# A change to a kernel

A Trainium2 kernel in Tile for eight cores. Each change is traced through the code before it is run; then its result is given, and at the end why.

## The inputs

From the reference program:

~~~python
kernel_name = 'mk_xattn_ffn_d1_seqx_r4_a95911'
~~~

The reference program's inputs, by name, type and shape, before any split over the cores:

~~~text
x: bfloat16 [32, 100, 256]
ctx_1024: bfloat16 [32, 361, 256]
mask_1x1xSxS2_fk1: bfloat16 [1, 1, 100, 361]
L0_xattn_WQ: bfloat16 [16, 256, 64]
L0_xattn_WK: bfloat16 [16, 256, 64]
L0_xattn_WV: bfloat16 [16, 256, 64]
L0_xattn_WO: bfloat16 [1024, 256]
L0_ffn_W1: bfloat16 [1024, 256]
L0_ffn_b1: bfloat16 [1024]
L0_ffn_W2: bfloat16 [256, 1024]
L0_ffn_b2: bfloat16 [256]
~~~

## The kernel

This version passes the check below. Lines that stand in the diff are not repeated here, as marked.

~~~python
import concourse.bass as bass
import concourse.tile as tile
from concourse import mybir
# ... lines 4 to 305 stand in the diff
~~~

## The check

Each version is built for the chip and then run in the instruction-level simulator with its race detector on. The run must end, and the outputs must be finite and agree with the reference within bounds. A version can fail by a data race, a semaphore race, a deadlock, NaN or inf, wrong values, a read of memory that it has not written, or a refusal by the build. The simulator fills memory that was never written with NaN and refuses most reads of bytes that still belong to an earlier tile. Tile gives a tile its slot at its first write; tiles of one tag take their slots in the order in which the code first writes them, while other ready work may be reordered; a deadlock over slots is found when the kernel is built. The race detector takes semaphore waits and drains, with what follows from them, as order. Queue order serves between TensorE's matmuls and transposes, except in the row-tile case below; on another engine it does not order a compute instruction's write after an earlier compute instruction's read, whatever the distance. It also counts as data races, when nothing orders them, two engines on one PSUM bank and 32-partition quadrant, reads included; two matmuls from different row tiles of one tiling mode into one bank and quadrant; and two Pool instructions in which different Q7 cores both read or both write the same 16 partitions, the cores being counted from each operand's start partition. A wait on an engine's compute instruction covers its earlier compute instructions. Most reads of SBUF or PSUM bytes last written under another tensor's name are refused, padding included.

## Change 1, to the kernel above

~~~diff
--- before.py
+++ after.py
@@ -4,302 +4,381 @@
 from concourse.kernels.custom_comms.mesh import tile_mesh_allgather_device
 BF = mybir.dt.bfloat16
 F32 = mybir.dt.float32
+I16 = mybir.dt.int16
 I8 = mybir.dt.int8
 ALU = mybir.AluOpType
 ACT = mybir.ActivationFunctionType
 AX = mybir.AxisListType
-MAGIC = 12582912.0
 NEG = -1.0e9
 GROUPS = [list(range(8))]
 NB, T, D, H, S = 4, 100, 256, 16, 361
 S0 = 256
 SL = S - S0
+RP = 116
 def input_shard_spec():
-    b = (("core_a", "core_b", "hbm"), None, None)
-    return {"x": b, "ctx_1024": b}
+    m = ("core_a", "core_b", "hbm")
+    return {"x": (m, None, None), "ctx_1024": (m, None, None),
+            "L0_ffn_W1": (m, None), "L0_ffn_W2": (None, m)}
 def kernel(tc, ins, outs):
     nc = tc.nc
     x, ctx, mask = ins["x"], ins["ctx_1024"], ins["mask_1x1xSxS2_fk1"]
     WQ, WK, WV, WO = (ins["L0_xattn_" + k] for k in ("WQ", "WK", "WV", "WO"))
     W1, b1, W2, b2 = (ins["L0_ffn_" + k] for k in ("W1", "b1", "W2", "b2"))
     out = outs[0]
+    V, G, A_, P_ = nc.vector, nc.gpsimd, nc.scalar, nc.tensor
     with (
         tc.sbuf_pool(name="c", bufs=1) as cp,
         tc.sbuf_pool(name="w", bufs=2) as wp,
         tc.psum_pool(name="ps", bufs=2) as pp,
     ):
+        ct = cp.tile([SL, NB, D], BF, name="ct")
+        nc.sync.dma_start(out=ct[:], in_=ctx[:, S0:S, :].rearrange("b s d -> s b d"))
         xin = cp.tile([T, NB, D], BF, name="xin")
-        nc.sync.dma_start(out=xin[:], in_=x.rearrange("b t d -> t b d"))
-        ct = cp.tile([SL, NB, D], BF, name="ct")
-        nc.scalar.dma_start(out=ct[:], in_=ctx[:, S0:S, :].rearrange("b s d -> s b d"))
+        nc.scalar.dma_start(out=xin[:], in_=x.rearrange("b t d -> t b d"))
+        mfull = cp.tile([RP, S], BF, name="mfull")
+        G.memset(mfull[96:112], 0.0)
         wk = cp.tile([128, 2, H, 64], BF, name="wk")
-        for c in range(2):
-            nc.sync.dma_start(out=wk[:, c], in_=WK.rearrange("h (p c) k -> c p h k", c=2)[c])
         wq = cp.tile([128, 2, H, 64], BF, name="wq")
-        for c in range(2):
-            nc.scalar.dma_start(out=wq[:, c], in_=WQ.rearrange("h (p c) k -> c p h k", c=2)[c])
-        mk = cp.tile([T, 4, SL], BF, name="mk")
-        nc.sync.dma_start(out=mk[:], in_=mask[0, 0, :, S0:S].unsqueeze(1).broadcast_to([T, 4, SL]))
-        lt = cp.tile([T + H, H, SL], BF, name="lt")
-        nc.gpsimd.memset(lt[0:H], 1.0)
-        nc.gpsimd.affine_select(out=lt[0:H], in_=lt[0:H], pattern=[[-1, H], [0, SL]],
-                                compare_op=ALU.is_equal, fill=0.0, base=0, channel_multiplier=1)
-        nc.scalar.dma_start(out=lt[H:H + T], in_=mask[0, 0, :, S0:S].unsqueeze(1).broadcast_to([T, H, SL]))
         wv = cp.tile([128, H, 2, 64], BF, name="wv")
-        nc.sync.dma_start(out=wv[:], in_=WV.rearrange("h (p c) k -> p h c k", c=2))
-        w1 = cp.tile([128, 8, D], BF, name="w1")
-        nc.scalar.dma_start(out=w1[:], in_=W1.rearrange("(p c) d -> p c d", c=8))
-        w2 = cp.tile([128, 2, 1024], BF, name="w2")
+        def load_half(hh):
+            hs = slice(8 * hh, 8 * hh + 8)
+            for c in range(2):
+                nc.sync.dma_start(out=wk[:, c, hs], in_=WK[hs].rearrange("h (p c) k -> c p h k", c=2)[c])
+            for c in range(2):
+                nc.sync.dma_start(out=wq[:, c, hs], in_=WQ[hs].rearrange("h (p c) k -> c p h k", c=2)[c])
+            if hh == 0:
+                nc.sync.dma_start(out=mfull[0:96], in_=mask[0, 0, 0:96])
+                nc.sync.dma_start(out=mfull[112:116], in_=mask[0, 0, 96:100])
+            nc.sync.dma_start(out=wv[:, hs], in_=WV[hs].rearrange("h (p c) k -> p h c k", c=2))
+        load_half(0)
+        w1 = cp.tile([128, D], BF, name="w1")
+        nc.sync.dma_start(out=w1[:], in_=W1[:, :])
+        w2 = cp.tile([128, 2, 128], BF, name="w2")
         nc.sync.dma_start(out=w2[:], in_=W2.rearrange("(c p) h -> p c h", c=2))
+        b1t = cp.tile([8, 128], BF, name="b1t")
+        nc.sync.dma_start(out=b1t[:], in_=b1[:].rearrange("(r p) -> r p", r=8))
+        load_half(1)
         wo = cp.tile([128, 8, D], BF, name="wo")
-        nc.scalar.dma_start(out=wo[:], in_=WO.rearrange("(c p) d -> p c d", c=8))
-        b1t = cp.tile([128, 8], BF, name="b1t")
-        nc.sync.dma_start(out=b1t[:], in_=b1[:].rearrange("(p c) -> p c", c=8))
+        nc.sync.dma_start(out=wo[:], in_=WO.rearrange("(c p) d -> p c d", c=8))
         b2t = cp.tile([T, D], BF, name="b2t")
         nc.sync.dma_start(out=b2t[:], in_=b2[:].unsqueeze(0).broadcast_to([T, D]))
+        def eye(ap, cols, fill, base):
+            G.affine_select(out=ap, in_=ap, pattern=[[-1, cols]], compare_op=ALU.not_equal, fill=fill,
+                            base=base, channel_multiplier=1)
         ident = cp.tile([128, 128], BF, name="ident")
-        nc.gpsimd.memset(ident[:], 0.0)
-        nc.gpsimd.affine_select(out=ident[:], in_=ident[:], pattern=[[-1, 128]],
-                                compare_op=ALU.not_equal, fill=1.0, base=0, channel_multiplier=1)
+        G.memset(ident[:], 0.0)
+        eye(ident[:], 128, 1.0, 0)
+        Rc = cp.tile([RP, T], BF, name="Rc")
+        G.memset(Rc[:], 0.0)
+        eye(Rc[:, 0:96], 96, NEG, 0)
+        eye(Rc[:, 96:100], 4, NEG, -112)
+        NR = 3
+        R = [cp.tile([RP, T], BF, name="R%d" % i) for i in range(NR)]
+        nm = [cp.tile([T, 104], BF, name="nm%d" % i) for i in range(NR)]
+        for i in range(NR):
+            G.tensor_copy(out=R[i][:], in_=Rc[:])
+            G.memset(nm[i][:], 0.0)
+        Vt = cp.tile([SL, NB, H, 65], BF, name="Vt")
+        G.memset(Vt[:, :, :, 64:65], 1.0)
+        lt = cp.tile([RP, 8, SL], BF, name="lt")
+        ones1 = cp.tile([1, 128], F32, name="ones1")
+        G.memset(ones1[:], 1.0)
+        mhalf = cp.tile([128, 4], F32, name="mhalf")
+        G.memset(mhalf[:], -0.5)
         identf = cp.tile([128, 128], F32, name="identf")
-        nc.gpsimd.memset(identf[:], 0.0)
-        nc.gpsimd.affine_select(out=identf[:], in_=identf[:], pattern=[[-1, 128]],
-                                compare_op=ALU.not_equal, fill=1.0, base=0, channel_multiplier=1)
-        cI = cp.tile([T, T], BF, name="cI")
-        nc.gpsimd.memset(cI[:], 0.0)
-        nc.gpsimd.affine_select(out=cI[:], in_=cI[:], pattern=[[-1, T]],
-                                compare_op=ALU.not_equal, fill=NEG, base=0, channel_multiplier=1)
-        R = cp.tile([T + H, NB, T], BF, name="R")
-        nc.gpsimd.memset(R[:], 0.0)
-        nc.gpsimd.affine_select(out=R[:], in_=R[:], pattern=[[0, NB], [-1, T]],
-                                compare_op=ALU.not_equal, fill=NEG, base=-H, channel_multiplier=1)
-        mhalf = cp.tile([128, 4], F32, name="mhalf")
-        nc.gpsimd.memset(mhalf[:], -0.5)
-        ones1 = cp.tile([1, 128], F32, name="ones1")
-        nc.gpsimd.memset(ones1[:], 1.0)
-        V = cp.tile([SL, NB, H, 65], BF, name="V")
-        nc.gpsimd.memset(V[:, :, :, 64:65], 1.0)
+        G.tensor_copy(out=identf[:], in_=ident[:])
         def ln_stats(src, b, mv):
             st = wp.tile([T, 6], F32, tag="st", name="st")
-            nc.vector.bn_stats(out=st[:], in_=src[:, b, :])
-            nc.vector.bn_aggr(out=mv[:, b, :], in_=st[:])
-        def rstd_of(mv, name):
-            ve = cp.tile([T, 4], F32, name=name + "ve")
-            rs = cp.tile([T, 4], F32, name=name)
-            nc.vector.tensor_scalar(out=ve[:], in0=mv[:, :, 1], scalar1=1e-5, scalar2=None, op0=ALU.add)
-            nc.gpsimd.tensor_tensor(out=rs[:], in0=ve[:], in1=mhalf[:T], op=ALU.pow)
-            return rs
+            V.bn_stats(out=st[:], in_=src[:, b, :])
+            V.bn_aggr(out=mv[:, b, :], in_=st[:])
+        ctT = cp.tile([128, 2, NB, SL], BF, name="ctT")
+        xnT = cp.tile([128, 2, NB, T], BF, name="xnT")
+        for c in range(2):
+            p = pp.tile([128, NB, SL + 1], BF, tag="m", name="pt")
+            for b in range(NB):
+                P_.transpose(p[:, b, :SL], ct[:, b, c::2], ident[:SL, :SL])
+            A_.copy(out=ctT[:, c], in_=p[:, :, :SL])
         mv1 = cp.tile([T, NB, 2], F32, name="mv1")
         for b in range(NB):
             ln_stats(xin, b, mv1)
-        rs1 = rstd_of(mv1, "rs1")
+        rs1 = cp.tile([T, NB], F32, name="rs1")
+        V.tensor_scalar(out=rs1[:], in0=mv1[:, :, 1], scalar1=1e-5, scalar2=None, op0=ALU.add)
+        G.tensor_tensor(out=rs1[:], in0=rs1[:], in1=mhalf[:T], op=ALU.pow)
         xn = cp.tile([T, NB, D], BF, name="xn")
         for b in range(NB):
-            nc.vector.tensor_scalar(out=xn[:, b, :], in0=xin[:, b, :], scalar1=mv1[:, b, 0:1],
-                                    scalar2=rs1[:, b:b + 1], op0=ALU.subtract, op1=ALU.mult)
-        xnT = cp.tile([128, 2, NB, T], BF, name="xnT")
-        ctT = cp.tile([128, 2, NB, SL], BF, name="ctT")
-        for c in range(2):
-            p = pp.tile([128, NB, SL + 1], BF, tag="m", name="pt")
-            for b in range(NB):
-                nc.tensor.transpose(p[:, b, :SL], ct[:, b, c::2], ident[:SL, :SL])
-            nc.vector.tensor_copy(out=ctT[:, c], in_=p[:, :, :SL])
+            V.tensor_scalar(out=xn[:, b, :], in0=xin[:, b, :], scalar1=mv1[:, b, 0:1],
+                            scalar2=rs1[:, b:b + 1], op0=ALU.subtract, op1=ALU.mult)
+        KT = cp.tile([128, 8, NB, SL], BF, name="KT")
+        QT = cp.tile([128, 8, NB, T], BF, name="QT")
+        def projK(hp):
+            p = pp.tile([128, NB, SL], F32, tag="m", name="pk")
+            for c in range(2):
+                P_.matmul(p[:], lhsT=wk[:, c, 2 * hp:2 * hp + 2, :], rhs=ctT[:, c], start=c == 0, stop=c == 1)
+            A_.copy(out=KT[:, hp], in_=p[:])
+        def projQ(hp):
+            p = pp.tile([128, NB, T], F32, tag="m", name="pq")
+            for c in range(2):
+                P_.matmul(p[:], lhsT=wq[:, c, 2 * hp:2 * hp + 2, :], rhs=xnT[:, c], start=c == 0, stop=c == 1)
+            V.tensor_scalar(out=QT[:, hp], in0=p[:], scalar1=0.125, scalar2=None, op0=ALU.mult)
+        def projV(hh, b):
+            p = pp.tile([SL, 8, 64], F32, tag="m", name="pv")
+            for c in range(2):
+                P_.matmul(p[:], lhsT=ctT[:, c, b, :], rhs=wv[:, 8 * hh:8 * hh + 8, c, :], start=c == 0, stop=c == 1)
+            A_.copy(out=Vt[:, b, 8 * hh:8 * hh + 8, 0:64], in_=p[:])
+        for hp in range(2):
+            projK(hp)
         for c in range(2):
             p = pp.tile([128, NB, T], BF, tag="m", name="pt")
             for b in range(NB):
-                nc.tensor.transpose(p[:, b, :], xn[:, b, c::2], ident[:T, :T])
-            nc.vector.tensor_copy(out=xnT[:, c], in_=p[:])
-        KT = cp.tile([128, 8, NB, SL], BF, name="KT")
-        QT = cp.tile([128, 8, NB, T], BF, name="QT")
-        for hp in range(8):
-            p = pp.tile([128, NB, SL], F32, tag="m", name="pk")
-            for c in range(2):
-                nc.tensor.matmul(p[:], lhsT=wk[:, c, 2 * hp:2 * hp + 2, :], rhs=ctT[:, c], start=c == 0, stop=c == 1)
-            nc.scalar.copy(out=KT[:, hp], in_=p[:])
-            p = pp.tile([128, NB, T], F32, tag="m", name="pq")
-            for c in range(2):
-                nc.tensor.matmul(p[:], lhsT=wq[:, c, 2 * hp:2 * hp + 2, :], rhs=xnT[:, c], start=c == 0, stop=c == 1)
-            nc.vector.tensor_scalar(out=QT[:, hp], in0=p[:], scalar1=0.125, scalar2=None, op0=ALU.mult)
+                P_.transpose(p[:, b, :], xn[:, b, c::2], ident[:T, :T])
+            V.tensor_copy(out=xnT[:, c], in_=p[:])
+        V.tensor_copy(out=lt[:], in_=mfull[:, S0:S].unsqueeze(1).broadcast_to([RP, 8, SL]))
+        G.affine_select(out=lt[96:112], in_=lt[96:112], pattern=[[-1, 8], [0, SL]],
+                        compare_op=ALU.not_equal, fill=1.0, base=0, channel_multiplier=1)
+        for hp in range(4):
+            if hp >= 2:
+                projK(hp)
+            projQ(hp)
+        AT = cp.tile([128, 8, NB, T], BF, name="AT")
         x2 = cp.tile([T, NB, D], F32, name="x2")
+        x2b = cp.tile([T, NB, D], F32, name="x2b")
+        mv2 = cp.tile([T, NB, 2], F32, name="mv2")
         mx2 = cp.tile([T, NB, 2], F32, name="mx2")
-        mv2 = cp.tile([T, NB, 2], F32, name="mv2")
-        for b in range(NB):
-            for hh in range(2):
-                p = pp.tile([SL, 8, 64], F32, tag="m", name="pv")
-                for c in range(2):
-                    nc.tensor.matmul(p[:], lhsT=ctT[:, c, b, :], rhs=wv[:, 8 * hh:8 * hh + 8, c, :], start=c == 0, stop=c == 1)
-                nc.scalar.copy(out=V[:, b, 8 * hh:8 * hh + 8, 0:64], in_=p[:])
-            nm = wp.tile([T, H], BF, tag="nm", name="nm")
-            for u in range(2):
-                sp = pp.tile([T, 2, 512], F32, tag="s", bufs=1, name="sp")
+        units = [(hh, b) for hh in range(2) for b in range(NB)]
+        PTs, As = {}, {}
+        def scores(u):
+            hh, b = units[u]
+            sp = pp.tile([T, 2, 512], F32, tag="s", bufs=1, name="sp")
+            for e in range(2):
+                P_.matmul(sp[:, e, :4 * SL], lhsT=Rc[:], rhs=lt[:, 0:4, :], start=True, stop=False)
+            for j in range(4):
                 for e in range(2):
-                    nc.tensor.matmul(sp[:, e, :4 * SL], lhsT=cI[:], rhs=mk[:], start=True, stop=False)
-                for j in range(4):
-                    for e in range(2):
-                        hp = 4 * u + j
-                        nc.tensor.matmul(sp[:, e, j * SL:(j + 1) * SL], lhsT=QT[64 * e:64 * e + 64, hp, b, :],
-                                         rhs=KT[64 * e:64 * e + 64, hp, b, :], start=False, stop=j == 3)
-                nc.vector.tensor_reduce(out=nm[:, 8 * u:8 * u + 8].rearrange("t (j e) -> t e j", e=2),
-                                        in_=sp[:, :, :4 * SL].rearrange("t e (j s) -> t e j s", j=4),
-                                        axis=AX.X, op=ALU.max, negate=True)
-            pm = pp.tile([H, T], BF, tag="m", name="pm")
-            nc.tensor.transpose(pm[:], nm[:], ident[:T, :T])
-            nc.vector.tensor_copy(out=R[0:H, b, :], in_=pm[:])
-            A = wp.tile([T, H, 64], BF, tag="A", name="A")
-            for u in range(2):
-                tp = pp.tile([SL, 2, 512], F32, tag="st", bufs=1, name="tp")
-                for j in range(4):
-                    for e in range(2):
-                        h = 8 * u + 2 * j + e
-                        nc.tensor.matmul(tp[:, e, j * T:(j + 1) * T], lhsT=lt[:, h, :], rhs=R[:, b, :],
-                                         start=j == 0, stop=False)
-                for j in range(4):
-                    for e in range(2):
-                        hp = 4 * u + j
-                        nc.tensor.matmul(tp[:, e, j * T:(j + 1) * T], lhsT=KT[64 * e:64 * e + 64, hp, b, :],
-                                         rhs=QT[64 * e:64 * e + 64, hp, b, :], start=False, stop=j == 3)
-                PT = wp.tile([SL, 4, 2, T], BF, tag="PT", name="PT")
-                nc.scalar.activation(out=PT[:].rearrange("s j e t -> s e j t"),
-                                     in_=tp[:, :, :4 * T].rearrange("s e (j t) -> s e j t", j=4), func=ACT.Exp)
-                for g in range(2):
-                    ap = pp.tile([T, 4, 65], F32, tag="av", name="ap")
-                    for i in range(4):
-                        h = 8 * u + 4 * g + i
-                        nc.tensor.matmul(ap[:, i, :], lhsT=PT[:, 2 * g + i // 2, i % 2, :], rhs=V[:, b, h, :], start=i == 0, stop=i == 3)
-                    rc = wp.tile([T, 4, 1], F32, tag="rc", name="rc")
-                    nc.vector.reciprocal(out=rc[:], in_=ap[:, :, 64:65])
-                    nc.vector.tensor_tensor(out=A[:, 8 * u + 4 * g:8 * u + 4 * g + 4, :], in0=ap[:, :, 0:64],
-                                            in1=rc[:].broadcast_to([T, 4, 64]), op=ALU.mult)
-            pA = pp.tile([128, 8, T], BF, tag="m", name="pA")
-            for hp in range(8):
-                nc.tensor.transpose(pA[:, hp, :], A[:, 2 * hp:2 * hp + 2, :], ident[:T, :T])
-            AT = wp.tile([128, 8, T], BF, tag="AT", name="AT")
-            nc.vector.tensor_copy(out=AT[:], in_=pA[:])
+                    hp = 4 * hh + j
+                    P_.matmul(sp[:, e, j * SL:(j + 1) * SL], lhsT=QT[64 * e:64 * e + 64, hp, b, :],
+                              rhs=KT[64 * e:64 * e + 64, hp, b, :], start=False, stop=j == 3)
+            V.tensor_reduce(out=nm[u % NR][:, 96:104].rearrange("t (j e) -> t e j", e=2),
+                            in_=sp[:, :, :4 * SL].rearrange("t e (j s) -> t e j s", j=4),
+                            axis=AX.X, op=ALU.max, negate=True)
+        def maxT(u):
+            pm = pp.tile([104, T], BF, tag="m", name="pm")
+            P_.transpose(pm[:], nm[u % NR][:], ident[:T, :T])
+            V.tensor_copy(out=R[u % NR][96:104], in_=pm[96:104])
+        def probs(u):
+            hh, b = units[u]
+            tp = pp.tile([SL, 2, 512], F32, tag="st", bufs=1, name="tp")
+            for j in range(4):
+                for e in range(2):
+                    P_.matmul(tp[:, e, j * T:(j + 1) * T], lhsT=lt[:, 2 * j + e, :], rhs=R[u % NR][:],
+                              start=j == 0, stop=False)
+            for j in range(4):
+                for e in range(2):
+                    hp = 4 * hh + j
+                    P_.matmul(tp[:, e, j * T:(j + 1) * T], lhsT=KT[64 * e:64 * e + 64, hp, b, :],
+                              rhs=QT[64 * e:64 * e + 64, hp, b, :], start=False, stop=j == 3)
+            PT = wp.tile([SL, 4, 2, T], BF, tag="PT", name="PT")
+            A_.activation(out=PT[:].rearrange("s j e t -> s e j t"),
+                          in_=tp[:, :, :4 * T].rearrange("s e (j t) -> s e j t", j=4), func=ACT.Exp)
+            PTs[u] = PT
+        def av(u):
+            hh, b = units[u]
+            PT = PTs.pop(u)
+            ap = pp.tile([T, 2, 512], F32, tag="av", bufs=1, name="ap")
+            for g in range(2):
+                for i in range(4):
+                    P_.matmul(ap[:, g, i * 65:(i + 1) * 65], lhsT=PT[:, 2 * g + i // 2, i % 2, :],
+                              rhs=Vt[:, b, 8 * hh + 4 * g + i, :], start=i == 0, stop=i == 3)
+            v = ap[:, :, 0:260].rearrange("t g (i k) -> t g i k", k=65)
+            rc = wp.tile([T, 2, 4, 1], F32, tag="rc", name="rc")
+            V.reciprocal(out=rc[:], in_=v[:, :, :, 64:65])
+            A = wp.tile([T, 2, 4, 64], BF, tag="A", name="A")
+            V.tensor_tensor(out=A[:], in0=v[:, :, :, 0:64], in1=rc[:].broadcast_to([T, 2, 4, 64]), op=ALU.mult)
+            As[u] = A
+        def aT(u):
+            hh, b = units[u]
+            A = As.pop(u)
+            pA = pp.tile([128, 4, T], BF, tag="m", name="pA")
+            Af = A[:].rearrange("t g i k -> t (g i k)")
+            for hp in range(4):
+                P_.transpose(pA[:, hp, :], Af[:, 128 * hp:128 * hp + 128], ident[:T, :T])
+            A_.copy(out=AT[:, 4 * hh:4 * hh + 4, b, :], in_=pA[:])
+        def after(b):
+            V.tensor_tensor(out=x2[:, b, :], in0=POS.pop(b)[:], in1=xin[:, b, :], op=ALU.add)
+            ln_stats(x2, b, mv2)
+            V.tensor_reduce(out=mx2[:, b, 0:1], in_=x2[:, b, :], axis=AX.X, op=ALU.max)
+            V.tensor_reduce(out=mx2[:, b, 1:2], in_=x2[:, b, :], axis=AX.X, op=ALU.min)
+        POS = {}
+        def wout(b):
             po = pp.tile([T, D], F32, tag="m", name="po")
             for hp in range(8):
-                nc.tensor.matmul(po[:], lhsT=AT[:, hp, :], rhs=wo[:, hp, :], start=hp == 0, stop=hp == 7)
-            nc.vector.tensor_tensor(out=x2[:, b, :], in0=po[:], in1=xin[:, b, :], op=ALU.add)
-            ln_stats(x2, b, mv2)
-            nc.vector.tensor_reduce(out=mx2[:, b, 0:1], in_=x2[:, b, :], axis=AX.X, op=ALU.max)
-            nc.vector.tensor_reduce(out=mx2[:, b, 1:2], in_=x2[:, b, :], axis=AX.X, op=ALU.min)
-        def wabsmax(w, name):
-            am = cp.tile([128, 1], F32, name=name)
-            nc.vector.tensor_reduce(out=am[:], in_=w, axis=AX.XY, op=ALU.max, apply_absolute_value=True)
-            return am
-        am1, am2 = wabsmax(w1[:], "am1"), wabsmax(w2[:], "am2")
-        pw = pp.tile([1, 2, 128], F32, tag="m", name="pw")
-        nc.tensor.transpose(pw[:, 0, :], am1[:], identf[:])
-        nc.tensor.transpose(pw[:, 1, :], am2[:], identf[:])
-        sw = cp.tile([1, 4], F32, name="sw")
-        nc.vector.tensor_reduce(out=sw[:, 0:2], in_=pw[:], axis=AX.X, op=ALU.max)
-        nc.vector.tensor_scalar(out=sw[:, 0:2], in0=sw[:, 0:2], scalar1=1.0 / 127.0, scalar2=1e-8, op0=ALU.mult, op1=ALU.max)
-        nc.vector.reciprocal(out=sw[:, 2:4], in_=sw[:, 0:2])
-        pb = pp.tile([128, 4], F32, tag="m", name="pb")
-        nc.tensor.matmul(pb[:], lhsT=ones1[:], rhs=sw[:], start=True, stop=True)
+                P_.matmul(po[:], lhsT=AT[:, hp, b, :], rhs=wo[:, hp, :], start=hp == 0, stop=hp == 7)
+            POS[b] = po
+            after(b)
+        def wmax():
+            am = cp.tile([128, 2], F32, name="am")
+            V.tensor_reduce(out=am[:, 0:1], in_=w1[:], axis=AX.X, op=ALU.max, apply_absolute_value=True)
+            V.tensor_reduce(out=am[:, 1:2], in_=w2[:], axis=AX.XY, op=ALU.max, apply_absolute_value=True)
+            pw = pp.tile([1, 2, 128], F32, tag="m", name="pw")
+            for k in range(2):
+                P_.transpose(pw[:, k, :], am[:, k:k + 1], identf[:])
+            wm = cp.tile([1, 2], F32, name="wm")
+            V.tensor_reduce(out=wm[:], in_=pw[:], axis=AX.X, op=ALU.max)
+            wev = cp.tile([1, 8, 2], F32, name="wev")
+            tile_mesh_allgather_device(tc, wev[:], wm[:], "R p f -> S p R f", replica_groups=GROUPS)
+            return wev
+        wmine = cp.tile([128, 512], BF, name="wmine")
+        wall = cp.tile([128, 8, 512], BF, name="wall")
         swb = cp.tile([128, 4], F32, name="swb")
-        nc.vector.tensor_copy(out=swb[:], in_=pb[:])
-        w1q = cp.tile([128, 8, D], BF, name="w1q")
-        w2q = cp.tile([128, 2, 1024], BF, name="w2q")
-        wtmp = cp.tile([128, 2, 2048], F32, name="wtmp")
-        for i, (w, wqt) in enumerate(((w1, w1q), (w2, w2q))):
-            wf = w[:].rearrange("p a b -> p (a b)")
-            nc.gpsimd.tensor_scalar(out=wtmp[:, i], in0=wf, scalar1=swb[:, 2 + i:3 + i], scalar2=MAGIC, op0=ALU.mult, op1=ALU.add)
-            nc.gpsimd.tensor_scalar(out=wqt[:].rearrange("p a b -> p (a b)"), in0=wtmp[:, i], scalar1=-MAGIC, scalar2=1.0, op0=ALU.add, op1=ALU.mult)
-        w1T = cp.tile([128, 2, 8, 128], BF, name="w1T")
-        w2T = cp.tile([128, 8, 2, 128], BF, name="w2T")
-        for dc in range(2):
-            p = pp.tile([128, 8, 128], BF, tag="m", name="pt1")
-            for c in range(8):
-                nc.tensor.transpose(p[:, c, :], w1q[:, c, dc * 128:(dc + 1) * 128], ident[:])
-            nc.vector.tensor_copy(out=w1T[:, dc], in_=p[:])
-        for cc in range(2):
-            p = pp.tile([128, 4, 2, 128], BF, tag="m", name="pt2")
-            for c in range(4):
-                for dc in range(2):
-                    nc.tensor.transpose(p[:, c, dc, :], w2q[:, dc, cc * 4 + c::8], ident[:])
-            nc.vector.tensor_copy(out=w2T[:, cc * 4:cc * 4 + 4], in_=p[:])
+        b1f = cp.tile([128, 8], F32, name="b1f")
+        def wquant(wev):
+            pb = pp.tile([128, 8, 2], F32, tag="m", name="pb")
+            P_.matmul(pb[:], lhsT=ones1[:], rhs=wev[:], start=True, stop=True)
+            V.tensor_reduce(out=swb[:, 0:2], in_=pb[:].rearrange("p r f -> p f r"), axis=AX.X, op=ALU.max)
+            V.tensor_scalar(out=swb[:, 0:2], in0=swb[:, 0:2], scalar1=1.0 / 127.0, scalar2=1e-8, op0=ALU.mult, op1=ALU.max)
+            V.reciprocal(out=swb[:, 2:4], in_=swb[:, 0:2])
+            w8 = cp.tile([128, 512], I8, name="w8")
+            wb = cp.tile([128, 512], BF, name="wb")
+            V.tensor_scalar(out=w8[:, 0:256], in0=w1[:], scalar1=swb[:, 2:3], scalar2=None, op0=ALU.mult)
+            V.tensor_scalar(out=w8[:, 256:512], in0=w2[:].rearrange("p c h -> p (c h)"), scalar1=swb[:, 3:4], scalar2=None, op0=ALU.mult)
+            G.tensor_copy(out=wb[:], in_=w8[:])
+            return wb
+        def wtrans(wb):
+            p = pp.tile([128, 4, 128], BF, tag="m", name="pwt")
+            for k in range(4):
+                P_.transpose(p[:, k, :], wb[:, 128 * k:128 * k + 128], ident[:])
+            V.tensor_copy(out=wmine[:], in_=p[:].rearrange("p k h -> p (k h)"))
+            tile_mesh_allgather_device(tc, wall[:], wmine[:], "R p f -> S p R f", replica_groups=GROUPS)
+            p = pp.tile([128, 8], BF, tag="m", name="pb1")
+            P_.transpose(p[:], b1t[:], ident[:8, :8])
+            V.tensor_copy(out=b1f[:], in_=p[:])
+        NU = len(units)
+        st = {}
+        scores(0)
+        for i in range(NU + 1):
+            if i < NU:
+                maxT(i)
+            if i + 1 < NU:
+                scores(i + 1)
+            if i >= 1:
+                av(i - 1)
+            if i < NU:
+                probs(i)
+            if i < NU:
+                projV(*units[i])
+            if i < 4:
+                projK(4 + i)
+                if i == 0:
+                    st["wev"] = wmax()
+                projQ(4 + i)
+            if i == 3:
+                st["wb"] = wquant(st["wev"])
+            if i == 4:
+                wtrans(st["wb"])
+            if i >= 1:
+                aT(i - 1)
+                if i >= 5:
+                    wout(units[i - 1][1])
         def exchange(pk, n, name):
             pt = pp.tile([1, 2, 128], F32, tag="m", name=name + "pt")
             for k in range(2):
-                nc.tensor.transpose(pt[:, k, :n], pk[:, k:k + 1], identf[:n, :n])
+                P_.transpose(pt[:, k, :n], pk[:, k:k + 1], identf[:n, :n])
             mine = cp.tile([1, 2], F32, name=name + "mine")
-            nc.vector.tensor_reduce(out=mine[:], in_=pt[:, :, :n], axis=AX.X, op=ALU.max)
+            V.tensor_reduce(out=mine[:], in_=pt[:, :, :n], axis=AX.X, op=ALU.max)
             every = cp.tile([1, 8, 2], F32, name=name + "every")
             tile_mesh_allgather_device(tc, every[:], mine[:], "R p f -> S p R f", replica_groups=GROUPS)
-            g = cp.tile([1, 2], F32, name=name + "g")
-            nc.vector.tensor_reduce(out=g[:], in_=every[:].rearrange("p r f -> p f r"), axis=AX.X, op=ALU.max)
-            q = cp.tile([1, 4], F32, name=name + "q")
-            nc.vector.tensor_tensor(out=q[:, 0:1], in0=g[:, 0:1], in1=g[:, 1:2], op=ALU.add)
-            nc.vector.tensor_scalar(out=q[:, 0:1], in0=q[:, 0:1], scalar1=1.0 / 255.0, scalar2=1e-8, op0=ALU.mult, op1=ALU.max)
-            nc.vector.reciprocal(out=q[:, 1:2], in_=q[:, 0:1])
-            nc.vector.tensor_scalar(out=q[:, 2:3], in0=g[:, 1:2], scalar1=q[:, 1:2], scalar2=MAGIC, op0=ALU.mult, op1=ALU.add)
-            nc.vector.tensor_scalar(out=q[:, 2:3], in0=q[:, 2:3], scalar1=-(MAGIC + 128.0), scalar2=-128.0, op0=ALU.add, op1=ALU.max)
-            nc.vector.tensor_scalar(out=q[:, 2:3], in0=q[:, 2:3], scalar1=127.0, scalar2=None, op0=ALU.min)
-            pq = pp.tile([128, 4], F32, tag="m", name=name + "pq")
-            nc.tensor.matmul(pq[:, 0:3], lhsT=ones1[:], rhs=q[:, 0:3], start=True, stop=True)
-            qb = cp.tile([128, 4], F32, name=name + "qb")
-            nc.vector.tensor_copy(out=qb[:, 0:3], in_=pq[:, 0:3])
-            return qb
-        rs2 = rstd_of(mv2, "rs2")
+            pq = pp.tile([128, 8, 2], F32, tag="m", name=name + "pq")
+            P_.matmul(pq[:], lhsT=ones1[:], rhs=every[:], start=True, stop=True)
+            g = cp.tile([128, 2], F32, name=name + "g")
+            V.tensor_reduce(out=g[:], in_=pq[:].rearrange("p r f -> p f r"), axis=AX.X, op=ALU.max)
+            q = cp.tile([128, 4], F32, name=name + "q")
+            V.tensor_tensor(out=q[:, 0:1], in0=g[:, 0:1], in1=g[:, 1:2], op=ALU.add)
+            V.tensor_scalar(out=q[:, 0:1], in0=q[:, 0:1], scalar1=1.0 / 255.0, scalar2=1e-8, op0=ALU.mult, op1=ALU.max)
+            V.reciprocal(out=q[:, 1:2], in_=q[:, 0:1])
+            return g, q
+        def limits(g, q, name):
+            r = cp.tile([128, 1], I16, name=name + "r")
+            V.tensor_scalar(out=r[:], in0=g[:, 1:2], scalar1=q[:, 1:2], scalar2=255.0, op0=ALU.mult, op1=ALU.min)
+            V.tensor_scalar(out=q[:, 2:3], in0=r[:], scalar1=0.0, scalar2=-1.0, op0=ALU.max, op1=ALU.mult)
+            V.tensor_scalar(out=q[:, 3:4], in0=q[:, 2:3], scalar1=255.0, scalar2=None, op0=ALU.add)
+        AB = cp.tile([T, 2, NB], F32, name="AB")
+        V.tensor_scalar(out=AB[:, 0], in0=mv2[:, :, 1], scalar1=1e-5, scalar2=None, op0=ALU.add)
+        G.tensor_tensor(out=AB[:, 0], in0=AB[:, 0], in1=mhalf[:T], op=ALU.pow)
         lm = cp.tile([T, 2, NB], F32, name="lm")
         for k in range(2):
-            nc.vector.tensor_tensor(out=lm[:, k, :], in0=mx2[:, :, k], in1=mv2[:, :, 0], op=ALU.subtract)
-            nc.vector.tensor_tensor(out=lm[:, k, :], in0=lm[:, k, :], in1=rs2[:], op=ALU.mult)
+            V.tensor_tensor(out=lm[:, k, :], in0=mx2[:, :, k], in1=mv2[:, :, 0], op=ALU.subtract)
+        V.tensor_tensor(out=lm[:], in0=lm[:], in1=AB[:, 0].unsqueeze(1).broadcast_to([T, 2, NB]), op=ALU.mult)
         pk1 = cp.tile([T, 2], F32, name="pk1")
-        nc.vector.tensor_reduce(out=pk1[:, 0:1], in_=lm[:, 0, :], axis=AX.X, op=ALU.max)
-        nc.vector.tensor_reduce(out=pk1[:, 1:2], in_=lm[:, 1, :], axis=AX.X, op=ALU.min, negate=True)
-        q1 = exchange(pk1, T, "e1")
-        A1 = cp.tile([T, 4], F32, name="A1")
-        B1 = cp.tile([T, 4], F32, name="B1")
-        nc.vector.tensor_scalar(out=A1[:], in0=rs2[:], scalar1=q1[:T, 1:2], scalar2=None, op0=ALU.mult)
-        nc.vector.tensor_tensor(out=B1[:], in0=mv2[:, :, 0], in1=A1[:], op=ALU.mult)
-        nc.vector.tensor_scalar(out=B1[:], in0=B1[:], scalar1=-1.0, scalar2=q1[:T, 2:3], op0=ALU.mult, op1=ALU.add)
-        s1 = cp.tile([128, 1], F32, name="s1")
-        nc.vector.tensor_tensor(out=s1[:], in0=q1[:, 0:1], in1=swb[:, 0:1], op=ALU.mult)
-        b1f = cp.tile([128, 8], F32, name="b1f")
-        nc.gpsimd.tensor_copy(out=b1f[:], in_=b1t[:])
-        q8 = cp.tile([T, NB, D], I8, name="q8")
+        V.tensor_reduce(out=pk1[:, 0:1], in_=lm[:, 0, :], axis=AX.X, op=ALU.max)
+        V.tensor_reduce(out=pk1[:, 1:2], in_=lm[:, 1, :], axis=AX.X, op=ALU.min, negate=True)
+        V.scalar_tensor_tensor(out=AB[:, 1], in0=mv2[:, :, 0], scalar=-1.0, in1=AB[:, 0], op0=ALU.mult, op1=ALU.mult)
+        gl = cp.tile([1, 1], F32, name="gl")
+        A_.activation(out=gl[:], in_=ones1[:, 0:1], func=ACT.Gelu)
+        g1, q1 = exchange(pk1, T, "e1")
+        ABq = cp.tile([T, 2, NB], F32, name="ABq")
+        V.tensor_scalar(out=ABq[:], in0=AB[:], scalar1=q1[:T, 1:2], scalar2=None, op0=ALU.mult)
+        r1 = cp.tile([T, NB, D], I16, name="r1")
         u1 = cp.tile([T, NB, D], BF, name="u1")
         for b in range(NB):
-            nc.vector.tensor_scalar(out=q8[:, b, :], in0=x2[:, b, :], scalar1=A1[:, b:b + 1], scalar2=B1[:, b:b + 1],
-                                    op0=ALU.mult, op1=ALU.add)
-            nc.vector.tensor_scalar(out=u1[:, b, :], in0=q8[:, b, :], scalar1=q1[:T, 2:3], scalar2=None, op0=ALU.subtract)
-        x2b = cp.tile([T, NB, D], F32, name="x2b")
-        nc.gpsimd.tensor_tensor(out=x2b[:], in0=x2[:], in1=b2t[:].unsqueeze(1).broadcast_to([T, NB, D]), op=ALU.add)
+            if b % 2 == 0:
+                V.tensor_scalar(out=r1[:, b, :], in0=x2[:, b, :], scalar1=ABq[:, 0, b:b + 1], scalar2=ABq[:, 1, b:b + 1],
+                                op0=ALU.mult, op1=ALU.add)
+            else:
+                A_.activation(out=r1[:, b, :], in_=x2[:, b, :], func=ACT.Identity, scale=ABq[:, 0, b:b + 1], bias=ABq[:, 1, b:b + 1])
+            if b == 0:
+                limits(g1, q1, "e1")
+            V.tensor_scalar(out=u1[:, b, :], in0=r1[:, b, :], scalar1=q1[:T, 2:3], scalar2=q1[:T, 3:4], op0=ALU.max, op1=ALU.min)
+        s1 = cp.tile([128, 1], F32, name="s1")
+        V.tensor_tensor(out=s1[:], in0=q1[:, 0:1], in1=swb[:, 0:1], op=ALU.mult)
+        for b in range(NB):
+            G.tensor_tensor(out=x2b[:, b], in0=x2[:, b], in1=b2t[:], op=ALU.add)
         uT = cp.tile([128, 2, NB, T], BF, name="uT")
         for c in range(2):
             p = pp.tile([128, NB, T], BF, tag="m", name="pt")
             for b in range(NB):
-                nc.tensor.transpose(p[:, b, :], u1[:, b, c * 128:(c + 1) * 128], ident[:T, :T])
-            nc.vector.tensor_copy(out=uT[:, c], in_=p[:])
-        hT = cp.tile([128, 8, NB, T], F32, name="hT")
-        hm = cp.tile([128, 2, 8], F32, name="hm")
+                P_.transpose(p[:, b, :], u1[:, b, c * 128:(c + 1) * 128], ident[:T, :T])
+            (V.tensor_copy, A_.copy)[c](out=uT[:, c], in_=p[:])
+        hT = cp.tile([128, 8, NB * T], BF, name="hT")
+        hm = cp.tile([128, 2, NB * T], BF, name="hm")
         for c in range(8):
-            p = pp.tile([128, NB, T], F32, tag="m", name="ph")
+            p = pp.tile([128, NB * T], F32, tag="av" if c % 2 else "m", bufs=1 if c % 2 else 2, name="ph")
             for k in range(2):
-                nc.tensor.matmul(p[:], lhsT=w1T[:, k, c, :], rhs=uT[:, k], start=k == 0, stop=k == 1)
-            nc.scalar.activation(out=hT[:, c], in_=p[:], func=ACT.Gelu, scale=s1[:], bias=b1f[:, c:c + 1])
-            nc.vector.tensor_reduce(out=hm[:, 0, c:c + 1], in_=hT[:, c], axis=AX.XY, op=ALU.max)
-            nc.vector.tensor_reduce(out=hm[:, 1, c:c + 1], in_=hT[:, c], axis=AX.XY, op=ALU.min)
+                P_.matmul(p[:], lhsT=wall[:, c, 128 * k:128 * k + 128], rhs=uT[:, k], start=k == 0, stop=k == 1)
+            A_.activation(out=hT[:, c], in_=p[:], func=ACT.Gelu, scale=s1[:], bias=b1f[:, c:c + 1])
+            if c >= 1:
+                for k, op in enumerate((ALU.max, ALU.min)):
+                    V.tensor_tensor(out=hm[:, k], in0=hT[:, 0] if c == 1 else hm[:, k], in1=hT[:, c], op=op)
         pk2 = cp.tile([128, 2], F32, name="pk2")
-        nc.vector.tensor_reduce(out=pk2[:, 0:1], in_=hm[:, 0], axis=AX.X, op=ALU.max)
-        nc.vector.tensor_reduce(out=pk2[:, 1:2], in_=hm[:, 1], axis=AX.X, op=ALU.min, negate=True)
-        q2 = exchange(pk2, 128, "e2")
+        V.tensor_reduce(out=pk2[:, 0:1], in_=hm[:, 0], axis=AX.X, op=ALU.max)
+        V.tensor_reduce(out=pk2[:, 1:2], in_=hm[:, 1], axis=AX.X, op=ALU.min, negate=True)
+        g2, q2 = exchange(pk2, 128, "e2")
+        h16 = cp.tile([128, 8, NB * T], I16, name="h16")
+        hu = cp.tile([128, 8, NB * T], BF, name="hu")
+        for c in range(8):
+            if c % 2 == 0:
+                V.tensor_scalar(out=h16[:, c], in0=hT[:, c], scalar1=q2[:, 1:2], scalar2=None, op0=ALU.mult)
+            else:
+                A_.activation(out=h16[:, c], in_=hT[:, c], func=ACT.Copy, scale=q2[:, 1:2])
+            if c == 0:
+                limits(g2, q2, "e2")
+            V.tensor_scalar(out=hu[:, c], in0=h16[:, c], scalar1=q2[:, 2:3], scalar2=q2[:, 3:4], op0=ALU.max, op1=ALU.min)
         s2 = cp.tile([128, 1], F32, name="s2")
-        nc.vector.tensor_tensor(out=s2[:], in0=q2[:, 0:1], in1=swb[:, 1:2], op=ALU.mult)
-        h8 = cp.tile([128, 8, NB, T], I8, name="h8")
-        hu = cp.tile([128, 8, NB, T], BF, name="hu")
+        V.tensor_tensor(out=s2[:], in0=q2[:, 0:1], in1=swb[:, 1:2], op=ALU.mult)
+        y = cp.tile([T, NB, D], BF, name="y")
+        ev = cp.tile([T, NB, 8, D], BF, name="ev")
+        pys = [pp.tile([T, D], F32, tag="m", name="py%d" % b) for b in range(2)]
+        pys2 = pp.tile([T, 2, 512], F32, tag="av", bufs=1, name="py23")
+        pys += [pys2[:, 0, 0:D], pys2[:, 1, 0:D]]
+        def mm2(b, c):
+            P_.matmul(pys[b][:] if b < 2 else pys[b], lhsT=hu[:, c, b * T:(b + 1) * T], rhs=wall[:, c, 256:512], start=c == 0, stop=c == 7)
+        def fin(b):
+            V.scalar_tensor_tensor(out=y[:, b, :], in0=pys[b][:] if b < 2 else pys[b], scalar=s2[:T], in1=x2b[:, b, :], op0=ALU.mult, op1=ALU.add)
+            tile_mesh_allgather_device(tc, ev[:, b], y[:, b], "R p f -> S p R f", replica_groups=GROUPS)
+            nc.sync.dma_start(out=out.rearrange("(r b) t d -> b t r d", b=NB)[b], in_=ev[:, b])
         for c in range(8):
-            nc.vector.tensor_scalar(out=h8[:, c], in0=hT[:, c], scalar1=q2[:, 1:2], scalar2=q2[:, 2:3], op0=ALU.mult, op1=ALU.add)
-            nc.vector.tensor_scalar(out=hu[:, c], in0=h8[:, c], scalar1=q2[:, 2:3], scalar2=None, op0=ALU.subtract)
-        y = cp.tile([T, NB, D], BF, name="y")
-        for b in range(NB):
-            p = pp.tile([T, D], F32, tag="m", name="py")
+            for b in range(2):
+                mm2(b, c)
+        fin(0)
+        fin(1)
+        for b in range(2, 4):
             for c in range(8):
-                nc.tensor.matmul(p[:], lhsT=hu[:, c, b, :], rhs=w2T[:, c], start=c == 0, stop=c == 7)
-            nc.vector.scalar_tensor_tensor(out=y[:, b, :], in0=p[:], scalar=s2[:T], in1=x2b[:, b, :], op0=ALU.mult, op1=ALU.add)
-        ev = cp.tile([T, 8, NB, D], BF, name="ev")
-        tile_mesh_allgather_device(tc, ev[:].rearrange("t r b d -> t r (b d)"), y[:].rearrange("t b d -> t (b d)"),
-                                   "R p f -> S p R f", replica_groups=GROUPS)
-        for r in range(8):
-            (nc.sync, nc.scalar)[r % 2].dma_start(out=out[4 * r:4 * r + 4].rearrange("b t d -> t b d"), in_=ev[:, r])
+                mm2(b, c)
+            fin(b)
~~~

### Trace

1. Hunks in order.
 - Constants: `I16` and `RP = 116` added, `MAGIC` dropped. W1 and W2 become sharded inputs.
 - Loads: `load_half(hh)` splits `wk`, `wq`, `wv`. `mfull` [116, 361] is new. `w1`, `w2` are one shard each.
 - Constants in SBUF: `Rc`, three `R`, three `nm` [100, 104], `lt` [116, 8, 105].
 - Projections become `projK`, `projQ`, `projV`, all on PSUM tag "m".
 - Attention becomes `scores`, `maxT`, `probs`, `av`, `aT`, `wout` over eight units in a software pipeline. `ap` on "av" becomes two banks with `bufs=1`.
 - Weights: `wmax`, `wquant`, `wtrans`, with two new gathers.
 - Quantisation goes through I16 and clamps. FFN tiles alternate "m" and "av". The output is four gathers and four stores.

2. Mask rows. `G.memset(mfull[96:112], 0.0)` and the loads to `mfull[0:96]` and `mfull[112:116]` cover all 116 rows. Does `lt` select the right head? `affine_select` on `lt[96:112]` fills 1.0 where p - j = 0, so row 96+j is one for head j of the half, and rows 104 to 111 stay zero. `Rc` has NEG at (p, p) for p < 96 and at (112+k, 96+k), with zeros in rows 96 to 111. The product `Rc`ᵀ·`lt` is therefore NEG times the mask, as `cI`·`mk` was. Closed by `eye(Rc[:, 96:100], 4, NEG, -112)`.

3. The max row. `nm[u % NR][:, 96:104]` is reduced with head order 2j+e. Columns 0 to 95 were zeroed by `G.memset(nm[i][:], 0.0)`. The transpose gives `pm` [104, 100], and rows 96:104 go to `R[u % NR][96:104]`. Start partition 96 is the same on both sides, and `lt[:, 2 * j + e, :]` picks row 96+2j+e. This closes.

4. PSUM space: "m" 2 banks, "s" 2, "st" 2, "av" 2 × 2 KiB × 1 buffer = 2; eight in all. `scores` uses 4·105 = 420 fp32 in a bank, `av` 260, `ph` 400. In `scores` and `probs`, the 64-row matmuls of row tile e write bank e only, so the two 64-row tiles do not share a bank. The `start` flags: in `probs`, j = 0 clears the bank's bits, later j overwrite clear columns, and the QK matmuls then add. The Trainium skill's page on PSUM allows that for disjoint columns.

5. The pipeline by hand. `units` is [(0,0),(0,1),(0,2),(0,3),(1,0),(1,1),(1,2),(1,3)]. Before the loop, `for hp in range(4)` with the earlier `projK(0)` and `projK(1)` has written `KT[:, 0..3]` and `QT[:, 0..3]`. `scores(0)` reads hp 0 to 3, which are written.
 - i = 0: `maxT(0)`, `scores(1)`, `probs(0)`, `projV(0,0)`, `projK(4)`, `wmax`, `projQ(4)`.
 - i = 1: `maxT(1)`, `scores(2)`, `av(0)` (V written at i = 0), `probs(1)`, `projV(0,1)`, `projK(5)`, `projQ(5)`, `aT(0)`.
 - i = 2: `scores(3)`, and at its end `projK(6)`, `projQ(6)`.
 - i = 3: `maxT(3)`, then `if i + 1 < NU: scores(i + 1)`, that is `scores(4)`.

6. What does `scores(4)` read? `hh, b = units[4]` gives (1, 0), and `hp = 4 * hh + j` runs 4, 5, 6, 7. At j = 3 it reads `QT[64 * e:64 * e + 64, 7, 0, :]` and `KT[64 * e:64 * e + 64, 7, 0, :]` for both e. Who has written hp 7? Only `projK(4 + i)` and `projQ(4 + i)` at i = 3, and those lines stand below `scores(i + 1)` in the same trip, after `av(2)`, `probs(3)` and `projV`.

7. Could scheduling save it? Dependencies are tracked in the order of the code. The matmul at j = 3 precedes the write, so the pair is a write after a read: `projK(7)`'s copy to `KT[:, 7]` is made to wait for the matmul, not the reverse. The tile KT already has its slot from `projK(0)`, so nothing stops the slice being read. KT and QT come from `cp` with `bufs=1` under their own tags, and no other line writes hp 7 earlier. The slice is unwritten on every schedule.

8. What follows from it. The simulator's fill makes the operands NaN, so `sp[:, e, 315:420]` holds NaN for unit 4. The reduction reads it, and the two NaN entries, if they survive the max, reach `R[1]` rows 102 and 103. In `probs(4)` those rows meet zeros of `lt` for the other heads, and 0 times NaN is NaN, so the damage would spread to the output. The root event is the read of never-written KT and QT bytes by the matmul in `scores(4)`.

9. Remaining places, briefly.
 - `probs(4)` at i = 4 reads hp 7 after `projK(7)`; that read is sound.
 - `av(4)` at i = 5 reads V of (1,0), written at i = 4.
 - `wout(0)` comes after `aT(4)` at i = 5, so all eight `AT` slices for b = 0 are written.
 - `wquant` at i = 3 reads `wev` from i = 0; `wtrans` at i = 4 reads `wb`.
 - Bias: `b1t` [8, 128] transposed gives `b1f[p, c]` = b1[128c + p], matching row shard c of W1 in `wall`.
 - `pys[0]` and `pys[1]` take the two "m" slots after `pt` and `pq` of `e2` are read; `py23` takes "av" after the last odd `ph`. No slot cycle appears.
 - The body of `tile_mesh_allgather_device` is not printed.

10. Weighing. The layout, banks and tags hold. The fault of steps 5 to 7 is certain: in trip 3 the second half's first scores are issued one head pair too early. It should be met as a read of never-written bytes in the simulator; the same fault might instead be named by the NaN it brings. The forecast is a failure by that unwritten read.

Verdict before the run: it reads memory that it has not written, or goes out of bounds (chance of passing: 4 in 100).

### Result

The version read memory that it had not written, or went out of bounds.

~~~text
concourse.bass_interp.WorkerFailure: Worker process crashed during simulation: 1 (exit code 1), 2 (exit code 1), 3 (exit code 1), 4 (exit code 1), 5 (exit code 1), 6 (exit code 1), 7 (exit code 1), 8 (exit code 1)
Worker 1 raised RuntimeError: Attempt to read data for sbuf tensor QT_204 (id: 40) accessed memory that's uninitialized
(The other workers' errors are in this exception's `raised`, and on stderr.)
~~~

## Trying a fix

Steps 5 to 7 of the trace already found this fault: the unwritten SBUF tensor QT_204 in the message is `QT`, read at head pair 7 by `scores(4)` in trip 3 before `projQ(7)`. `KT` has the same gap. Both projections must stand before that call.

~~~diff
--- before.py
+++ after.py
@@ -265,9 +265,12 @@
             if i < NU:
                 projV(*units[i])
-            if i < 4:
+            if i < 3:
                 projK(4 + i)
                 if i == 0:
                     st["wev"] = wmax()
                 projQ(4 + i)
+                if i == 2:
+                    projK(7)
+                    projQ(7)
             if i == 3:
                 st["wb"] = wquant(st["wev"])
~~~

Trip 2 now ends with head pairs 6 and 7 written, so `scores(4)` in trip 3 finds pairs 4 to 7 complete in `KT` and `QT`. The two calls add no tile; each "m" tile is still evacuated by its own copy, and the PSUM total stays at eight banks. The remaining risk is a fault that the early stop hid, above all in the unprinted gather, now called seven times, or in the new I16 rounding. Chance of passing: 77 in 100.

The patched version passed the check.

The pass confirms that head pair 7 is written before `scores(4)` reads it; it does not show a chip's behaviour, since the patched version was not run on one. The patch cures the fault and gives up only the filling of trip 3 with pair 7's projections. The forecast's "now called seven times" is false: one gather in `wmax`, one in `wtrans`, two in `exchange` and four in `fin` make eight.

## Why change 1 failed

The rule that decides is that a read needs a write earlier in the code: Tile takes its dependencies from code order, so a writer placed lower waits for the read instead of feeding it. The printed code places `projQ(7)` below `scores(4)`, and the message bears out the unwritten read. Before the change, `for hp in range(8)` projected all eight pairs ahead of the attention loop.

A chip would have the same fault: the matmul would multiply whatever bytes lie in SBUF, giving a row maximum from stale data. `scores(4)` feeds only that maximum, and `probs(4)` reads the pair after its write, so the division by the row sum would cancel a wrong shift. The output would be harmed where the stale maximum is not finite, or far enough off for the exponentials to overflow or vanish. Not run.

The trace in hindsight. The forecast before the run was right, and steps 5 to 7 decided it. Recounted: 4·105 = 420 and 4·65 = 260 fp32 fit a 512-value bank, and "m", "s", "st" and "av" make 8 banks. The result settles which symptom step 10 left open: the simulator stopped at the read, before any NaN could spread as step 8 described. Step 9 left `tile_mesh_allgather_device` unprinted. The patched version keeps the gathers, slots and bias path of step 9 and differs only in this loop, so its pass bears those readings out.

To carry over. When a change software-pipelines a loop and delays producers into it, list for each trip the slices the look-ahead call reads and the trip, and the place in it, that writes them, above all at the trip where the unit index crosses into the second half.
